# Moving the final addition of the softplus time step from VectorE to GpSimd, with new reuse waits and shorter VectorE pipelining in the first stage

A Trainium2 kernel in raw Bass, reviewed for correctness before it was run.

## The reference

~~~python
import numpy as np
import jax
import jax.numpy as jnp
def _softmax(x, axis=-1):
    return jax.nn.softmax(x, axis=axis)
def _gelu(x):
    return jax.nn.gelu(x, approximate=True)
def _silu(x):
    return jax.nn.silu(x)
def _sigmoid(x):
    return jax.nn.sigmoid(x)
def _layernorm(x, axis=-1, eps=1e-05):
    m = jnp.mean(x, axis=axis, keepdims=True)
    v = jnp.var(x, axis=axis, keepdims=True)
    return (x - m) / jnp.sqrt(v + eps)
def _scatter_add(tgt, idx, src, axis=0):
    return tgt.at[idx].add(src)
def _segment_sum(src, seg, n):
    return jax.ops.segment_sum(src, seg, n)
kernel_name = 'mk_early_fusion_d1_tok_img512_r4_073b1d'
def setup_inputs(seed: int=0):
    np.random.seed(seed)
    _w = jnp.asarray
    def _rec_inputs():
        import jax
        import jax.numpy as jnp
        _rk = jax.random.key(seed)
        x = -0.000178447 + 0.99995 * jax.random.normal(jax.random.fold_in(_rk, 1), (16, 3, 176, 208), jnp.float32)
        txt = -0.051393 + 1.14128 * jax.random.normal(jax.random.fold_in(_rk, 2), (16, 128, 128), jnp.float32)
        return (x, txt)
    x, txt = _rec_inputs()
    def _L0_tok_setup():
        import jax, jax.numpy as jnp
        import numpy as np
        P1, P2, C = (16, 16, 3)
        PW, PH = (176 // P1, 208 // P2)
        key = jax.random.key(seed)
        k1, k2, k3, k4, k5 = jax.random.split(key, 5)
        B, D = (64, 128)
        patch_dim = P1 * P2 * C
        return {'x': jax.random.normal(k1, (B, C, PW * P1, PH * P2), dtype=jnp.float32), 'W': jax.random.normal(k2, (D, patch_dim), dtype=jnp.float32) * 0.02, 'b': jax.random.normal(k3, (D,), dtype=jnp.float32) * 0.02, 'cls_token': jax.random.uniform(k4, (1, 1, D), dtype=jnp.float32), 'pos_emb': jax.random.normal(k5, (1, PW * PH + 1, 1), dtype=jnp.float32)}
    _L0_tok_all = _L0_tok_setup()
    _L0_tok_in = {k: v for k, v in _L0_tok_all.items() if k in ('W', 'b', 'cls_token', 'pos_emb')}
    del _L0_tok_all
    def _L0_attn_setup():
        import jax, jax.numpy as jnp
        import numpy as np
        B, T, DM = (2, 256, 128)
        DS, K = (16, 4)
        DI = DM * 2
        def _pscan(a, b):
            s = jnp.exp(jnp.cumsum(jnp.log(jnp.clip(a, 1e-06)), axis=1))
            return s * jnp.cumsum(b / (s + 1e-08), axis=1)
        def _forward(x, in_w, in_b, conv_w, conv_b, xp_w, xp_b, dt_w, dt_b, A_log, D_skip, out_w, out_b, ln_g, ln_b):
            res = x
            xz = x @ in_w.T + in_b
            x_, z = (xz[..., :DI], xz[..., DI:])
            xc = jax.lax.conv_general_dilated(x_.transpose(0, 2, 1), conv_w, window_strides=(1,), padding=[(K - 1, 0)], feature_group_count=DI, dimension_numbers=('NCH', 'OIH', 'NCH'))
            x_ = (xc + conv_b[None, :, None]).transpose(0, 2, 1)
            x_ = x_ * jax.nn.sigmoid(x_)
            bcd = x_ @ xp_w.T + xp_b
            B_s = bcd[..., :DS]
            C_s = bcd[..., DS:2 * DS]
            dt = jax.nn.softplus(bcd[..., 2 * DS:] @ dt_w.T + dt_b)
            A = -jnp.exp(A_log)
            dA = jnp.exp(dt[..., None] * A)
            dB = dt[..., None] * B_s[:, :, None, :]
            h = _pscan(dA, dB * x_[..., None])
            y = jnp.sum(h * C_s[:, :, None, :], axis=-1) + D_skip * x_
            o = y * (z * jax.nn.sigmoid(z)) @ out_w.T + out_b + res
            mu = jnp.mean(o, axis=-1, keepdims=True)
            var = jnp.mean(jnp.square(o - mu), axis=-1, keepdims=True)
            return (o - mu) / jnp.sqrt(var + 1e-05) * ln_g + ln_b
        key = jax.random.key(seed)
        ks = jax.random.split(key, 16)
        s = 0.02
        inp = {'x': jax.random.normal(ks[0], (B, T, DM), jnp.float32), 'in_w': jax.random.normal(ks[1], (2 * DI, DM), jnp.float32) * s, 'in_b': jnp.zeros((2 * DI,), jnp.float32), 'conv_w': jax.random.normal(ks[2], (DI, 1, K), jnp.float32) * s, 'conv_b': jnp.zeros((DI,), jnp.float32), 'xp_w': jax.random.normal(ks[3], (2 * DS + DI, DI), jnp.float32) * s, 'xp_b': jnp.zeros((2 * DS + DI,), jnp.float32), 'dt_w': jax.random.normal(ks[4], (DI, DI), jnp.float32) * s, 'dt_b': jnp.zeros((DI,), jnp.float32), 'A_log': jnp.log(jnp.broadcast_to(jnp.arange(1, DS + 1, dtype=jnp.float32)[None, :], (DI, DS))), 'D_skip': jnp.ones((DI,), jnp.float32), 'out_w': jax.random.normal(ks[5], (DM, DI), jnp.float32) * s, 'out_b': jnp.zeros((DM,), jnp.float32), 'ln_g': jnp.ones((DM,), jnp.float32), 'ln_b': jnp.zeros((DM,), jnp.float32)}
        return inp
    _L0_attn_all = _L0_attn_setup()
    _L0_attn_in = {k: v for k, v in _L0_attn_all.items() if k in ('in_w', 'in_b', 'conv_w', 'conv_b', 'xp_w', 'xp_b', 'dt_w', 'dt_b', 'A_log', 'D_skip', 'out_w', 'out_b', 'ln_g', 'ln_b')}
    del _L0_attn_all
    def _L0_ffn_setup():
        import jax, jax.numpy as jnp
        import numpy as np
        B, T, D = (4, 2048, 128)
        E, F, CAP = (8, 512, 1024)
        key = jax.random.key(seed)
        ks = jax.random.split(key, 6)
        s = 0.02
        return {'x': jax.random.normal(ks[0], (B, T, D), dtype=jnp.float32), 'Wr': jax.random.normal(ks[1], (D, E), dtype=jnp.float32) * s, 'W1': jax.random.normal(ks[2], (E, D, F), dtype=jnp.float32) * s, 'b1': jax.random.normal(ks[3], (E, F), dtype=jnp.float32) * s, 'W2': jax.random.normal(ks[4], (E, F, D), dtype=jnp.float32) * s, 'b2': jax.random.normal(ks[5], (E, D), dtype=jnp.float32) * s}
    _L0_ffn_all = _L0_ffn_setup()
    _L0_ffn_in = {k: v for k, v in _L0_ffn_all.items() if k in ('Wr', 'W1', 'b1', 'W2', 'b2')}
    del _L0_ffn_all
    return {'x': x, 'txt': txt, 'L0_tok_W': _L0_tok_in['W'], 'L0_tok_b': _L0_tok_in['b'], 'L0_tok_cls_token': _L0_tok_in['cls_token'], 'L0_tok_pos_emb': _L0_tok_in['pos_emb'], 'L0_attn_in_w': _L0_attn_in['in_w'], 'L0_attn_in_b': _L0_attn_in['in_b'], 'L0_attn_conv_w': _L0_attn_in['conv_w'], 'L0_attn_conv_b': _L0_attn_in['conv_b'], 'L0_attn_xp_w': _L0_attn_in['xp_w'], 'L0_attn_xp_b': _L0_attn_in['xp_b'], 'L0_attn_dt_w': _L0_attn_in['dt_w'], 'L0_attn_dt_b': _L0_attn_in['dt_b'], 'L0_attn_A_log': _L0_attn_in['A_log'], 'L0_attn_D_skip': _L0_attn_in['D_skip'], 'L0_attn_out_w': _L0_attn_in['out_w'], 'L0_attn_out_b': _L0_attn_in['out_b'], 'L0_attn_ln_g': _L0_attn_in['ln_g'], 'L0_attn_ln_b': _L0_attn_in['ln_b'], 'L0_ffn_Wr': _L0_ffn_in['Wr'], 'L0_ffn_W1': _L0_ffn_in['W1'], 'L0_ffn_b1': _L0_ffn_in['b1'], 'L0_ffn_W2': _L0_ffn_in['W2'], 'L0_ffn_b2': _L0_ffn_in['b2']}
def reference(x, txt, L0_tok_W, L0_tok_b, L0_tok_cls_token, L0_tok_pos_emb, L0_attn_in_w, L0_attn_in_b, L0_attn_conv_w, L0_attn_conv_b, L0_attn_xp_w, L0_attn_xp_b, L0_attn_dt_w, L0_attn_dt_b, L0_attn_A_log, L0_attn_D_skip, L0_attn_out_w, L0_attn_out_b, L0_attn_ln_g, L0_attn_ln_b, L0_ffn_Wr, L0_ffn_W1, L0_ffn_b1, L0_ffn_W2, L0_ffn_b2):
    import jax
    import jax.numpy as jnp
    def _L0_tok_ref(x, W, b, cls_token, pos_emb):
        import jax, jax.numpy as jnp
        import numpy as np
        P1, P2, C = (16, 16, 3)
        PW, PH = (176 // P1, 208 // P2)
        B = x.shape[0]
        patches = x.reshape(B, C, PW, P1, PH, P2)
        patches = patches.transpose(0, 2, 4, 3, 5, 1).reshape(B, PW * PH, P1 * P2 * C)
        proj = jnp.einsum('bnp,dp->bnd', patches, W) + b
        cls = jnp.broadcast_to(cls_token, (B, 1, cls_token.shape[-1]))
        out = jnp.concatenate([cls, proj], axis=1) + pos_emb
        return out
    def _L0_attn_ref(x, in_w, in_b, conv_w, conv_b, xp_w, xp_b, dt_w, dt_b, A_log, D_skip, out_w, out_b, ln_g, ln_b):
        import jax, jax.numpy as jnp
        import numpy as np
        B, T, DM = (2, 256, 128)
        DS, K = (16, 4)
        DI = DM * 2
        def _pscan(a, b):
            s = jnp.exp(jnp.cumsum(jnp.log(jnp.clip(a, 1e-06)), axis=1))
            return s * jnp.cumsum(b / (s + 1e-08), axis=1)
        def _forward(x, in_w, in_b, conv_w, conv_b, xp_w, xp_b, dt_w, dt_b, A_log, D_skip, out_w, out_b, ln_g, ln_b):
            res = x
            xz = x @ in_w.T + in_b
            x_, z = (xz[..., :DI], xz[..., DI:])
            xc = jax.lax.conv_general_dilated(x_.transpose(0, 2, 1), conv_w, window_strides=(1,), padding=[(K - 1, 0)], feature_group_count=DI, dimension_numbers=('NCH', 'OIH', 'NCH'))
            x_ = (xc + conv_b[None, :, None]).transpose(0, 2, 1)
            x_ = x_ * jax.nn.sigmoid(x_)
            bcd = x_ @ xp_w.T + xp_b
            B_s = bcd[..., :DS]
            C_s = bcd[..., DS:2 * DS]
            dt = jax.nn.softplus(bcd[..., 2 * DS:] @ dt_w.T + dt_b)
            A = -jnp.exp(A_log)
            dA = jnp.exp(dt[..., None] * A)
            dB = dt[..., None] * B_s[:, :, None, :]
            h = _pscan(dA, dB * x_[..., None])
            y = jnp.sum(h * C_s[:, :, None, :], axis=-1) + D_skip * x_
            o = y * (z * jax.nn.sigmoid(z)) @ out_w.T + out_b + res
            mu = jnp.mean(o, axis=-1, keepdims=True)
            var = jnp.mean(jnp.square(o - mu), axis=-1, keepdims=True)
            return (o - mu) / jnp.sqrt(var + 1e-05) * ln_g + ln_b
        return _forward(x, in_w, in_b, conv_w, conv_b, xp_w, xp_b, dt_w, dt_b, A_log, D_skip, out_w, out_b, ln_g, ln_b)
    def _L0_ffn_ref(x, Wr, W1, b1, W2, b2):
        import jax, jax.numpy as jnp
        import numpy as np
        B, T, D = (4, 2048, 128)
        E, F, CAP = (8, 512, 1024)
        Bb, Tt, Dd = x.shape
        N = Bb * Tt
        C = min(CAP, N)
        x_flat = x.reshape(N, Dd)
        logits = x_flat @ Wr
        probs = jax.nn.softmax(logits, axis=0)
        vals, idx = jax.lax.top_k(probs.T, C)
        selected = x_flat[idx]
        h = jax.nn.gelu(jnp.einsum('ecd,edf->ecf', selected, W1) + b1[:, None, :], approximate=False)
        out_e = jnp.einsum('ecf,efd->ecd', h, W2) + b2[:, None, :]
        weighted = vals[..., None] * out_e
        output = jnp.zeros_like(x_flat).at[idx.reshape(-1)].add(weighted.reshape(-1, Dd))
        return output.reshape(Bb, Tt, Dd)
    h = _L0_tok_ref(x, L0_tok_W, L0_tok_b, L0_tok_cls_token, L0_tok_pos_emb)
    h = jnp.concatenate([h, txt], axis=1)
    h = h + _L0_attn_ref(_layernorm(h, axis=-1), L0_attn_in_w, L0_attn_in_b, L0_attn_conv_w, L0_attn_conv_b, L0_attn_xp_w, L0_attn_xp_b, L0_attn_dt_w, L0_attn_dt_b, L0_attn_A_log, L0_attn_D_skip, L0_attn_out_w, L0_attn_out_b, L0_attn_ln_g, L0_attn_ln_b)
    h = h + _L0_ffn_ref(_layernorm(h, axis=-1), L0_ffn_Wr, L0_ffn_W1, L0_ffn_b1, L0_ffn_W2, L0_ffn_b2)
    return h
_drawn_inputs = setup_inputs
def setup_inputs(seed=0):
    import zlib
    import numpy as np
    out = dict(_drawn_inputs(seed))
    spreads = {'L0_attn_in_b': (0.0, 0.8),
     'L0_attn_conv_b': (0.0, 0.8),
     'L0_attn_xp_b': (0.0, 0.8),
     'L0_attn_dt_b': (0.0, 0.8),
     'L0_attn_D_skip': (1.0, 0.6),
     'L0_attn_out_b': (0.0, 0.497),
     'L0_attn_ln_g': (1.0, 0.2),
     'L0_attn_ln_b': (0.0, 0.1)}
    factors = {'L0_tok_b': 2.779,
     'L0_attn_in_w': 8.0,
     'L0_attn_conv_w': 8.0,
     'L0_attn_xp_w': 8.0,
     'L0_attn_dt_w': 8.0,
     'L0_attn_A_log': 8.0,
     'L0_attn_out_w': 8.0,
     'L0_ffn_Wr': 64.0,
     'L0_ffn_W1': 64.0,
     'L0_ffn_b1': 64.0,
     'L0_ffn_W2': 61.273,
     'L0_ffn_b2': 64.0}
    for name, (base, spread) in spreads.items():
        noise = np.random.default_rng([zlib.crc32(name.encode()), seed]).standard_normal(out[name].shape)
        drawn = base * np.exp(spread * noise) if base else spread * noise
        out[name] = jnp.asarray(drawn.astype(out[name].dtype))
    for name, factor in factors.items():
        out[name] = (out[name] * factor).astype(out[name].dtype)
    return out
~~~

## The kernel before

This version passed the check below.

Parts that the change does not touch are left out, as marked.

~~~python
from contextlib import ExitStack
import concourse.bass as bass
from concourse import mybir
ALU = mybir.AluOpType
ACT = mybir.ActivationFunctionType
AX = mybir.AxisListType
F32 = mybir.dt.float32
BF16 = mybir.dt.bfloat16
I32 = mybir.dt.int32
P = 128
B = 16
NPATCH = 143
TI = NPATCH + 1
T = TI + 128
KT = 6
NH = 2
NS = 16
KC = 4
E = 8
FT = 4
CAP = 1024
UNIT = 512
UNITS = E * CAP // UNIT
TPU = UNIT // P
NG = B * T // UNIT
SETS = 6
LOG_FLOOR = -13.815510557964274
LOG_EPS_HALF = 9.210340371976184
SERIES_BELOW = 1.0 / 128
KB = -(-T // P)
NBITS = 30
WAYS = 4
NSTEP = NBITS // 2
S_GONE = -104.0
RANGES = [(0, 16, 16), (16, 48, 8), (64, T - 64, 2)]
V_INB, V_CB, V_DTIN, V_DTB, V_D, V_OUTB, V_LNG, V_LNB, V_EPS, V_LE, V_B1 = 0, 4, 6, 8, 10, 12, 13, 14, 15, 16, 17
NV = V_B1 + E * FT
# ... lines 38 to 43 left out
def skewed(eng, head, tail):
# ... lines 45 to 55 left out
    tail(B - 1, 1, False)
def pipelined(eng, *steps):
    lag = max(g for _, g in steps)
    start = lag + 2 + lag % 2
# ... lines 60 to 69 left out
    for i in range(B, B + lag):
        turn(i)
def freed(eng, sem, b, back, per=1):
    if not isinstance(b, int):
        eng.wait_ge(sem, b * per + (1 - back) * per)
# ... lines 75 to 78 left out
def build_program(nc, patches, txt, tokw, tok_rows, tok_cols, vecs, inw, convw, xpw, xprow, xpb, dtw, alog, outw, wr,
                  w1, w2, b2, ident_c, sel_c, group_c, below_c, mean_c, steps_c, iota_c, place_c, out):
    h_save = nc.dram_tensor("h_save", [P, B, T], F32, kind="Internal").ap()
    x_rows = nc.dram_tensor("x_rows", [B * T, P], F32, kind="Internal").ap()
    with ExitStack() as ctx:
        def sb(name, shape, dt=F32):
            return ctx.enter_context(nc.sbuf_tensor(name, shape, dt))
        def sem(name):
            return ctx.enter_context(nc.semaphore(name))
        bank = [ctx.enter_context(nc.psum_tensor(f"bank{i}", [P, 512], F32)) for i in range(8)]
        WORK = 10952
# ... lines 90 to 92 left out
        xs = sb("xs", [P, B, NH, T])
        dt = sb("dt", [P, B, NH, T])
        dtx = sb("dtx", [P, B, NH, T])
        bc = sb("bc", [96, B, T], BF16)
# ... lines 97 to 126 left out
        hT = view(work, 0, B, T)
        oT = dt[:, :, :, :].rearrange("p b h t -> p (b h t)")[:, 0:B * T].rearrange("p (b t) -> p b t", b=B)
        class Scratch:
            def __init__(self, off=B * T):
# ... lines 131 to 141 left out
        def row(arr, b):
            return arr[:, bass.ds(b, 1), :].rearrange("p o t -> p (o t)")
        def both(arr, b):
            return arr[:, bass.ds(b, 1), :, :].rearrange("p o h t -> p (o h) t")
        stage_done = [sem(f"stage{k}_done") for k in range(3)]
# ... lines 147 to 149 left out
        passed = sem("passed")
        def apart(eng):
            eng.sem_inc(passed, 1)
        block = ctx.enter_context(nc.Block())
        class Norm:
# ... lines 155 to 159 left out
            def pe_mean(self, b, s):
                pe = nc.tensor
                pe.wait_ge(self.src_ok, b + 1)
                freed(pe, self.turn[0].cent, b, self.turn[1])
                pe.matmul(bank[5][:, 0:T], meanm[:, :], row(self.src, b), start=True, stop=True).then_inc(self.mean, 1)
            def pe_var(self, b, s):
                pe = nc.tensor
                pe.wait_ge(self.sq, b + 1)
                freed(pe, self.turn[0].log, b, self.turn[1])
                pe.matmul(bank[6][:, 0:T], meanm[:, :], self.sqb[s], start=True, stop=True).then_inc(self.var, 1)
            def act_square(self, b, s):
                act = nc.scalar
                act.wait_ge(self.cent, b + 1)
                freed(act, self.var, b, 2)
                act.activation(self.sqb[s], row(self.dst, b), ACT.Square).then_inc(self.sq, 1)
            def act_rstd(self, b, s):
# ... lines 176 to 179 left out
                act.wait_ge(self.log, b + 1)
                freed(act, self.out, b, 2)
                act.activation(self.rsb[s], self.logb[s], ACT.Exp, scale=-0.5).then_inc(self.rstd, 1)
            def dve_center(self, b, s):
                dve = nc.vector
                dve.wait_ge(self.mean, b + 1)
                dve.tensor_tensor(row(self.dst, b), row(self.src, b), bank[5][:, 0:T], ALU.subtract).then_inc(
                    self.cent, 1)
            def dve_scale(self, b, s):
                dve = nc.vector
                dve.wait_ge(self.rstd, b + 1)
# ... lines 191 to 193 left out
            sem(n) for n in ("consts_in", "late_in", "tok_mm", "tok_ev", "in_mm", "in_ev", "conv_tap", "conv_ok",
                             "c_exp", "c_log", "c_sig", "x_ok", "pads_ok", "nvec_ok", "negA_exp", "negA_ok",
                             "h_saved"))
        batch_in = [sem(f"batch_in{s}") for s in range(2)]
        m = Scratch()
        pat = [view(first, i * KT * TI, KT, TI) for i in range(2)]
        tokw_s = view(first, 2 * KT * TI, KT, P)
        dlog = [view(first, 2 * KT * TI + KT * P + i * NH * T, NH, T) for i in range(2)]
        tokr_s = m.take(P, rows=3)
        tokc_s = m.take(TI, rows=3)
        xpad = m.two(NH, T + KC - 1)
        norm_in = Norm("norm_in", hT, xn, tok_ev, m)
        EARLY = [(vec[:, :], vecs), (tokw_s, tokw), (tokr_s, tok_rows), (tokc_s, tok_cols), (meanm[:, :], mean_c),
                 (inw_s[:, :], inw), (convw_s[:, :], convw)]
        LATE = [(ident[:, :], ident_c), (xpw_s[:, :, :], xpw), (xprow_s[:, :, :], xprow), (xpb_s[:, :], xpb), (dtw_s[:, :, :], dtw),
                (negA[:, :, :], alog), (outw_s[:, :, :], outw), (wr_s[:, :], wr), (sel[:, :, :], sel_c), (group[:, :], group_c), (below[:, :], below_c),
                (steps[:, :, :], steps_c), (lowx[:, :], iota_c)]
        (w_mm, w_ev, bias_ok, xp_mm, bcf_ev, dt_mm, dt_abs, dt_exp, dt_log, dt_relu, dt_ser, dt_mask, dt_sel, dt_ok,
         dtx_ok, bc_rest, bc_q, bc_mid, bc_low, y_ok) = (sem(n) for n in (
             "w_mm", "w_ev", "bias_ok", "xp_mm", "bcf_ev", "dt_mm", "dt_abs", "dt_exp", "dt_log", "dt_relu",
             "dt_ser", "dt_mask", "dt_sel", "dt_ok", "dtx_ok", "bc_rest", "bc_q", "bc_mid", "bc_low", "y_ok"))
        drel = m.two(NH, T)
        dser, dmask = m.take(NH, T), m.take(NH, T, dtype=I32)
        bcf, bcr = m.two(T, rows=32), m.take(T, rows=32)
        bcq = m.two(T, rows=32, dtype=BF16)
        def steps_pe(pe):
            def setup():
                pe.wait_ge(late_in, 16 * len(LATE))
                for a in range(NH):
                    for k in range(NH):
                        mm = nc.tensor.matmul(bank[(4, 7)[a]][:, 0:NH * P], xprow_s[:, k, a * P:(a + 1) * P],
                                              dtw_s[:, k, :], start=(k == 0), stop=(k == NH - 1))
                    mm.then_inc(w_mm, 1)
                for h in range(NH):
                    for k in range(NH):
                        mm = nc.tensor.matmul(bank[1][:, h:h + 1], dtw_s[:, k, h * P:(h + 1) * P],
                                              vec[:, V_DTIN + k:V_DTIN + k + 1], start=(k == 0), stop=(k == NH - 1))
                mm.then_inc(w_mm, 1)
                pe.wait_ge(w_ev, NH)
                pe.wait_ge(bias_ok, 1)
            def rows(b, s):
                freed(pe, bcf_ev, b, 1)
                apart(pe)
                for k in range(NH):
                    mm = nc.tensor.matmul(bank[1][0:32, 0:T], xpw_s[:, k, :], both(xs, b)[:, k, :],
                                          start=(k == 0), stop=(k == NH - 1))
                mm.then_inc(xp_mm, 1)
            def steps(b, s):
                if isinstance(b, int) and b == 0:
                    setup()
                pe.wait_ge(x_ok, b + 1)
                freed(pe, dt_relu, b, 1, NH)
                for h in range(NH):
                    for k in range(NH):
                        mm = nc.tensor.matmul(bank[(4, 7)[h]][:, 0:T], wdt[:, k, h * P:(h + 1) * P],
                                              both(xs, b)[:, k, :], start=(k == 0), stop=(k == NH - 1))
                mm.then_inc(dt_mm, 1)
            return steps, rows
        def steps_act(act):
            def setup(b, s):
                if not (isinstance(b, int) and b == 0):
                    return
                act.wait_ge(late_in, 16 * len(LATE))
                nc.scalar.activation(negA[:, :, :], negA[:, :, :], ACT.Exp).then_inc(negA_exp, 1)
                for a in range(NH):
                    act.wait_ge(w_mm, a + 1)
                    nc.scalar.copy(wdt[:, a, :], bank[(4, 7)[a]][:, 0:NH * P]).then_inc(w_ev, 1)
                act.wait_ge(bias_ok, 1)
            def sp_a(b, s):
                act.wait_ge(dt_mm, b + 1)
                apart(act)
                for h in range(NH):
                    a = nc.scalar.activation(both(dt, b)[:, h, :], bank[(4, 7)[h]][:, 0:T], ACT.Abs,
                                             bias=dt_bias[:, h:h + 1])
                a.then_inc(dt_abs, 1)
            def sp_e(b, s):
                act.wait_ge(dt_abs, b + 1)
                apart(act)
                nc.scalar.activation(both(dt, b), both(dt, b), ACT.Exp, scale=-1.0).then_inc(dt_exp, 1)
            def sp_l(b, s):
                act.wait_ge(dt_exp, b + 1)
                freed(act, dt_ok, b, 2)
                apart(act)
                nc.scalar.activation(dlog[s], both(dt, b), ACT.Ln, bias=1.0).then_inc(dt_log, 1)
            def rows(b, s):
                act.wait_ge(xp_mm, b + 1)
                freed(act, bc_rest, b, 2)
                nc.scalar.activation(bcf[s], bank[1][0:32, 0:T], ACT.Identity, bias=xpb_s[:, :])
                nc.scalar.activation(row(bc, b)[0:32, :], bank[1][0:32, 0:T], ACT.Identity,
                                     bias=xpb_s[:, :]).then_inc(bcf_ev, 1)
            def middle(b, s):
                act.wait_ge(bc_q, b + 1)
                nc.scalar.copy(row(bc, b)[32:64, :], bcq[s]).then_inc(bc_mid, 1)
            def skip(b, s):
                act.wait_ge(dtx_ok, b + 1)
                for h in range(NH):
                    nc.scalar.activation(both(xs, b)[:, h, :], both(xs, b)[:, h, :], ACT.Copy,
                                         scale=vec[:, V_D + h:V_D + h + 1]).then_inc(y_ok, 1)
            return setup, sp_a, sp_e, sp_l, rows, middle, skip
        def steps_dve(dve):
            def setup(b, s):
                if not (isinstance(b, int) and b == 0):
                    return
                dve.wait_ge(w_mm, NH + 1)
                nc.vector.tensor_tensor(dt_bias[:, :], bank[1][:, 0:NH], vec[:, V_DTB:V_DTB + NH],
                                        ALU.add).then_inc(bias_ok, 1)
                dve.wait_ge(negA_exp, 1)
                nc.vector.tensor_scalar(negA[:, :, :], negA[:, :, :], -1.0, None, ALU.mult).then_inc(negA_ok, 1)
            def relu(b, s):
                dve.wait_ge(dt_abs, b + 1)
                for h in range(NH):
                    nc.vector.tensor_scalar(drel[s][:, h, :], bank[(4, 7)[h]][:, 0:T], dt_bias[:, h:h + 1], 0.0,
                                            ALU.add, ALU.max).then_inc(dt_relu, 1)
            def series(b, s):
                dve.wait_ge(dt_exp, b + 1)
                nc.vector.tensor_scalar(dser, both(dt, b), 1.0 / 3, -0.5, ALU.mult, ALU.add).then_inc(dt_ser, 1)
                nc.vector.tensor_scalar(dmask, both(dt, b), SERIES_BELOW, None, ALU.is_lt).then_inc(dt_mask, 1)
            def series_end(b, s):
                dve.wait_ge(dt_ser, 3 * b + 1)
                nc.vector.tensor_tensor(dser, dser, both(dt, b), ALU.mult).then_inc(dt_ser, 1)
                dve.wait_ge(dt_ser, 3 * b + 2)
                nc.vector.scalar_tensor_tensor(dser, dser, 1.0, both(dt, b), ALU.add, ALU.mult).then_inc(dt_ser, 1)
                dve.wait_ge(dt_ser, 3 * b + 3)
                dve.wait_ge(dt_mask, b + 1)
                dve.wait_ge(dt_log, b + 1)
                apart(dve)
                nc.vector.copy_predicated(dlog[s], dmask, dser).then_inc(dt_sel, 1)
            def total(b, s):
                dve.wait_ge(dt_sel, b + 1)
                dve.wait_ge(dt_relu, 2 * b + 2)
                nc.vector.tensor_tensor(both(dt, b), dlog[s], drel[s], ALU.add).then_inc(dt_ok, 1)
            return setup, relu, series, series_end, total
        def steps_pool(pool):
            def rests(b, s):
                pool.wait_ge(bcf_ev, b + 1)
                apart(pool)
                nc.gpsimd.tensor_tensor(bcr, bcf[s], row(bc, b)[0:32, :], ALU.subtract).then_inc(bc_rest, 1)
                pool.wait_ge(bc_rest, b + 1)
                freed(pool, bc_mid, b, 2)
                apart(pool)
                nc.gpsimd.tensor_copy(bcq[s], bcr).then_inc(bc_q, 1)
                pool.wait_ge(bc_q, b + 1)
                apart(pool)
                nc.gpsimd.tensor_tensor(row(bc, b)[64:96, :], bcr, bcq[s], ALU.subtract).then_inc(bc_low, 1)
                pool.wait_ge(bc_low, b + 1)
            def times_x(b, s):
                pool.wait_ge(dt_ok, b + 1)
                apart(pool)
                nc.gpsimd.tensor_tensor(both(dtx, b), both(dt, b), both(xs, b), ALU.mult).then_inc(dtx_ok, 1)
            return rests, times_x
        def start_sync(sp):
            def load(b, s, first):
                if not first:
                    sp.wait_ge(tok_mm, b - 1)
                sp.dma_start(pat[s], patches[bass.ds(b, 1)].rearrange("o p k n -> (o p) k n")).then_inc(
                    batch_in[s], 16)
                sp.dma_start(row(hT, b)[:, TI:T], txt[:, bass.ds(b, 1), :].rearrange("p o t -> p (o t)")).then_inc(
                    batch_in[s], 16)
            each_batch(sp, load)
        def start_pe(pe):
            pe.wait_ge(consts_in, 16 * len(EARLY))
            def tok(b, s):
                freed(pe, tok_ev, b, 1)
                nc.tensor.matmul(bank[0][:, 0:TI], tokr_s, tokc_s, start=True, stop=False)
                pe.wait_ge(batch_in[s], b * 16 + (32 - 16 * s))
                for k in range(KT):
                    mm = nc.tensor.matmul(bank[0][:, 0:TI], tokw_s[:, k, :], pat[s][:, k, :], start=False,
                                          stop=(k == KT - 1))
                mm.then_inc(tok_mm, 1)
            def inproj(b, s):
                pe.wait_ge(norm_in.out, b + 1)
                freed(pe, in_ev, b, 1)
                for h in range(NH):
                    mm = nc.tensor.matmul(bank[2 + h][:, 0:T],
                                          inw_s[:, h * P:(h + 1) * P], row(xn, b), start=True, stop=True)
                mm.then_inc(in_mm, 1)
            steps, rows = steps_pe(pe)
            pipelined(pe, (norm_in.pe_mean, 1), (tok, 0), (inproj, 2), (norm_in.pe_var, 1), (steps, 5), (rows, 5))
        def start_act(act):
            for dst, src in EARLY:
                act.dma_start(dst, src).then_inc(consts_in, 16)
            nc.scalar.preload_act_table_set("natural_log_exp_and_others")
            act.wait_ge(consts_in, 16 * len(EARLY))
            act.wait_ge(nvec_ok, 1)
            def evict(b, s):
                act.wait_ge(tok_mm, b + 1)
                nc.scalar.copy(row(hT, b)[:, 0:TI], bank[0][:, 0:TI]).then_inc(tok_ev, 1)
            def pad(b, s):
                act.wait_ge(in_mm, b + 1)
                freed(act, conv_ok, b, 2)
                for h in range(NH):
                    a = nc.scalar.activation(xpad[s][:, h, KC - 1:], bank[2 + h][:, 0:T], ACT.Identity, bias=vec[:, V_INB + h:V_INB + h + 1])
                a.then_inc(in_ev, 1)
            def c_e(b, s):
                act.wait_ge(conv_ok, b + 1)
                apart(act)
                nc.scalar.activation(both(dtx, b), both(xs, b), ACT.Exp, scale=-1.0).then_inc(c_exp, 1)
            def c_l(b, s):
                act.wait_ge(c_exp, b + 1)
                apart(act)
                nc.scalar.activation(both(dtx, b), both(dtx, b), ACT.Ln, bias=1.0).then_inc(c_log, 1)
            def c_s(b, s):
                act.wait_ge(c_log, b + 1)
                apart(act)
                nc.scalar.activation(both(dtx, b), both(dtx, b), ACT.Exp, scale=-1.0).then_inc(c_sig, 1)
            setup, sp_a, sp_e, sp_l, rows, middle, skip = steps_act(act)
            pipelined(act, (c_e, 4), (norm_in.act_square, 1), (c_l, 4), (evict, 0), (c_s, 4), (pad, 2),
                      (norm_in.act_rstd, 1), (setup, 5), (sp_a, 5), (rows, 5), (sp_e, 5), (middle, 7), (sp_l, 5),
                      (skip, 8))
        def start_dve(dve):
            for s in range(2):
                nc.vector.memset(xpad[s][:, :, 0:KC - 1], 0.0).then_inc(pads_ok, 1)
            dve.wait_ge(consts_in, 16 * len(EARLY))
            nc.vector.tensor_scalar(nvec[:, :], vec[:, V_INB:V_INB + 2 * NH], -1.0, None, ALU.mult).then_inc(nvec_ok, 1)
            dve.wait_ge(pads_ok, 2)
            def conv(b, s):
                dve.wait_ge(in_ev, b + 1)
                for k in range(KC):
                    for h in range(NH):
                        tap = convw_s[:, h * KC + k:h * KC + k + 1]
                        x_k, to = xpad[s][:, h, k:k + T], both(xs, b)[:, h, :]
                        if k == 0:
                            a = nc.vector.tensor_scalar(to, x_k, tap, vec[:, V_CB + h:V_CB + h + 1], ALU.mult,
                                                        ALU.add)
                        else:
                            dve.wait_ge(conv_tap, b * 7 + (NH * k + h - 1))
                            a = nc.vector.scalar_tensor_tensor(to, x_k, tap, to, ALU.mult, ALU.add)
                        a.then_inc(conv_ok if k == KC - 1 and h == NH - 1 else conv_tap, 1)
            setup, relu, series, series_end, total = steps_dve(dve)
            pipelined(dve, (relu, 6), (norm_in.dve_scale, 2), (norm_in.dve_center, 1), (total, 7), (series, 6),
                      (series_end, 6), (conv, 3), (setup, 5))
        def start_pool(pool):
            for dst, src in LATE:
                pool.dma_start(dst, src).then_inc(late_in, 16)
            def silu(b, s):
                pool.wait_ge(c_sig, b + 1)
                apart(pool)
                nc.gpsimd.tensor_tensor(both(xs, b), both(xs, b), both(dtx, b), ALU.mult).then_inc(x_ok, 1)
            rests, times_x = steps_pool(pool)
            pipelined(pool, (silu, 4), (rests, 6), (times_x, 7))
        TILE = max(NH * g * (1 + tl) for _, tl, g in RANGES)
        m = Scratch(0)
        s_mask, s_u = m.take(TILE), m.take(TILE)
        s_a, s_L, s_w = m.two(TILE), m.two(TILE), m.two(TILE)
        s_c = m.two(512)
        carryL, carryH = m.take(NS, B * NH), m.take(NS, B * NH)
        s_max, s_dead, ones_c = m.take(NS), m.take(NS), m.take(1)
        alive = [m.take(NS, rows=1, dtype=I32) for _ in RANGES]
        alive4 = [m.take(NS // 4, rows=1, dtype=I32) for _ in RANGES]
        S = {n: sem(f"scan_{n}") for n in ("bmm", "cmm", "ccopy", "clip", "logsum", "logtail", "decay", "gate", "src",
                                           "inp", "state", "tail", "out", "added")}
        OF = {"pe": ("bmm", "cmm"), "act": ("ccopy", "decay", "gate"), "pool": ("out", "added"),
              "dve": ("clip", "logsum", "logtail", "src", "inp", "state", "tail")}
        s_zero, s_pads, s_skip, s_flag, s_count = (
            sem(n) for n in ("scan_zero", "scan_pads", "scan_skip", "scan_flag", "scan_count"))
        LAST = len(RANGES) - 1
        def tiles_before(r):
            return sum(B // gb * NS for _, _, gb in RANGES[:r])
        def scan_starts(eng, who):
            for n in OF[who]:
                eng.sem_inc(S[n], 2)
        def until(eng, name, k):
            eng.wait_ge(S[name], k + 3)
        class Tile:
            def __init__(self, r, n, g, s):
                self.t0, self.tl, self.gb = RANGES[r]
                self.carried, self.carries = r > 0, r < LAST
                self.k = tiles_before(r) + n * (B // self.gb) + g
                self.g, self.n, self.s = g, n, s
                self.segs = self.gb * NH
            def flat(self, buf):
                return buf[:, 0:self.segs * (1 + self.tl)]
            def seg(self, buf):
                return self.flat(buf).rearrange("p (s t) -> p s t", s=self.segs)
            def body(self, buf):
                return self.seg(buf)[:, :, 1:]
            def body_bh(self, buf):
                return self.seg(buf).rearrange("p (b h) t -> p b h t", h=NH)[:, :, :, 1:]
            def array(self, arr):
                return arr[:, bass.ds(self.g * self.gb, self.gb), :, self.t0:self.t0 + self.tl]
            def rows_bc(self):
                return bc[:, bass.ds(self.g * self.gb, self.gb), self.t0:self.t0 + self.tl]
            def per_token(self, ap):
                return ap[:, 0:self.gb * self.tl].rearrange("p (b o t) -> p b o t", b=self.gb, o=1).to_broadcast(
                    [P, self.gb, NH, self.tl])
            def carry(self, arr):
                return arr[:, bass.ds(self.n, 1), bass.ds(self.g * self.segs, self.segs)].rearrange("p o s -> p (o s)")
        def tiles(eng, who, before_range, turn):
            def run(r, tile, count):
                turn(tile(0, 0), None)
                if count > 2:
                    with eng.Fori(0, count // 2 - 1) as i:
                        for s in range(2):
                            turn(tile(i * 2 + s + 1, 1 - s), tile(i * 2 + s, s))
                turn(tile(count - 1, 1), tile(count - 2, 0))
                turn(None, tile(count - 1, 1))
            before_range(0)
            run(0, lambda n, s: Tile(0, n, 0, s), NS)
            for r in range(1, len(RANGES)):
                before_range(r)
                eng.wait_ge(s_flag, 2 * r)
                groups = B // RANGES[r][2]
                def skip(states):
                    eng.drain().then_inc(s_skip, 1)
                    for name in OF[who]:
                        eng.sem_inc(S[name], states * groups)
                with eng.Fori(0, NS // 4) as q:
                    with eng.If(eng.value_load(alive4[r][0:1, bass.ds(q, 1)], min_val=0, max_val=P) != 0):
                        with eng.Fori(0, 4) as j:
                            n = eng.snap(q * 4 + j)
                            with eng.If(eng.value_load(alive[r][0:1, bass.ds(n, 1)], min_val=0, max_val=P) != 0):
                                run(r, lambda g, s: Tile(r, n, g, s), groups)
                            with eng.Else():
                                skip(1)
                    with eng.Else():
                        skip(4)
        def scan_pe(pe):
            scan_starts(pe, "pe")
            def count_dead(r):
                if r:
                    pe.wait_ge(s_count, 2 * r - 1)
                    nc.tensor.matmul(bank[4][0:1, 0:NS], ones_c, s_dead, start=True, stop=True).then_inc(s_count, 1)
            def spread(x):
                n = x.gb * x.tl
                until(pe, "src", x.k - 2)
                nc.tensor.matmul(bank[x.s][:, 0:n], sel[:, bass.ds(x.n, 1), :].rearrange("p o m -> p (o m)"),
                                 x.rows_bc(), start=True, stop=True).then_inc(S["bmm"], 1)
                until(pe, "ccopy", x.k - 2)
                nc.tensor.matmul(bank[2 + x.s][:, 0:n],
                                 sel[:, bass.ds(x.n + NS, 1), :].rearrange("p o m -> p (o m)"),
                                 x.rows_bc(), start=True, stop=True).then_inc(S["cmm"], 1)
            tiles(pe, "pe", count_dead, lambda h, t: h and spread(h))
        def scan_act(act):
            scan_starts(act, "act")
            act.wait_ge(h_saved, 16)
            def head(x):
                until(act, "clip", x.k)
                until(act, "state", x.k - 2)
                nc.scalar.activation(x.body(s_a[x.s]), x.body(s_u), ACT.Exp).then_inc(S["decay"], 1)
                until(act, "logtail" if x.carries else "logsum", x.k)
                nc.scalar.activation(x.flat(s_L[x.s]), x.flat(s_L[x.s]), ACT.Tanh, scale=0.5,
                                     bias=vec[:, V_LE:V_LE + 1]).then_inc(S["gate"], 1)
                until(act, "cmm", x.k)
                until(act, "out", x.k - 2)
                nc.scalar.copy(s_c[x.s][:, 0:x.gb * x.tl], bank[2 + x.s][:, 0:x.gb * x.tl]).then_inc(S["ccopy"], 1)
            tiles(act, "act", nothing, lambda h, t: h and head(h))
        def scan_dve(dve):
            scan_starts(dve, "dve")
            dve.wait_ge(h_saved, 16)
            def before_range(r):
# ... lines 544 to 562 left out
            def clip(x):
# ... lines 564 to 568 left out
                for h in range(NH):
                    a = nc.vector.tensor_scalar(x.body_bh(s_u)[:, :, h, :], x.array(dt)[:, :, h, :],
                                                negA[:, h, bass.ds(x.n, 1)], LOG_FLOOR, ALU.mult, ALU.max)
                a.then_inc(S["clip"], 1)
# ... lines 573 to 614 left out
        def scan_pool(pool):
            scan_starts(pool, "pool")
            def sum_up(x):
                until(pool, "tail" if x.carries else "state", x.k)
                until(pool, "ccopy", x.k)
                apart(pool)
                nc.gpsimd.tensor_tensor(x.body_bh(s_w[x.s]), x.body_bh(s_w[x.s]), x.per_token(s_c[x.s]),
                                        ALU.mult).then_inc(S["out"], 1)
                until(pool, "out", x.k)
                until(pool, "added", x.k - 1)
                apart(pool)
                nc.gpsimd.tensor_tensor(x.array(xs), x.array(xs), x.body_bh(s_w[x.s]), ALU.add).then_inc(S["added"], 1)
            tiles(pool, "pool", nothing, lambda h, t: t and sum_up(t))
        (z_mm, z_exp, z_log, z_sig, z_gate, yz_ok, o_mm, o_ok, aff_ok, h2_ok, lg_mm, lg_ev, h_back) = (
# ... lines 629 to 631 left out
        zsig = m.two(NH, T)
        lg = view(dt[:, :, :, :].rearrange("p b h t -> p (b h t)"), B * T, B, T, rows=E)
        norm1, norm2 = Norm("norm_blk", oT, oT, o_ok, m), Norm("norm_moe", hT, xn, h2_ok, m)
        norm1.turn, norm2.turn = (norm2, 2), (norm1, -1)
        def block_pe(pe):
            def z(b, s):
                freed(pe, z_gate, b, 2)
                for h in range(NH):
                    mm = nc.tensor.matmul(bank[2 * s + h][:, 0:T], inw_s[:, (NH + h) * P:(NH + h + 1) * P],
                                          row(xn, b), start=True, stop=True)
                mm.then_inc(z_mm, 1)
            def outproj(b, s):
                pe.wait_ge(yz_ok, b + 1)
                freed(pe, o_ok, b, 1)
                for k in range(NH):
                    mm = nc.tensor.matmul(bank[4][:, 0:T], outw_s[:, k, :], both(dtx, b)[:, k, :],
                                          start=(k == 0), stop=(k == NH - 1))
                mm.then_inc(o_mm, 1)
            def logits(b, s):
                pe.wait_ge(norm2.out, b + 1)
                freed(pe, lg_ev, b, 1)
                nc.tensor.matmul(bank[7][0:E, 0:T], wr_s[:, :], row(xn, b), start=True, stop=True).then_inc(lg_mm, 1)
            pipelined(pe, (norm1.pe_mean, 4), (outproj, 3), (z, 0), (norm2.pe_mean, 5), (norm1.pe_var, 4),
                      (logits, 6), (norm2.pe_var, 5))
        def block_act(act):
            nc.scalar.preload_act_table_set("natural_log_exp_and_others")
            def z_e(b, s):
                act.wait_ge(z_mm, b + 1)
                freed(act, z_gate, b, 2)
                for h in range(NH):
                    a = nc.scalar.activation(zsig[s][:, h, :], bank[2 * s + h][:, 0:T], ACT.Exp, scale=-1.0,
# ... lines 663 to 670 left out
            def logits(b, s):
                act.wait_ge(lg_mm, b + 1)
                nc.scalar.copy(row(lg, b), bank[7][0:E, 0:T]).then_inc(lg_ev, 1)
            pipelined(act, (norm1.act_square, 4), (z_s, 1), (z_e, 0), (norm2.act_square, 5), (norm1.act_rstd, 4),
                      (z_l, 0), (logits, 6), (norm2.act_rstd, 5))
        def block_dve(dve):
            def gate(b, s):
                dve.wait_ge(z_sig, b + 1)
                for h in range(NH):
                    a = nc.vector.scalar_tensor_tensor(both(dtx, b)[:, h, :], bank[2 * s + h][:, 0:T],
                                                       vec[:, V_INB + NH + h:V_INB + NH + h + 1], zsig[s][:, h, :],
                                                       ALU.add, ALU.mult)
# ... lines 683 to 687 left out
            def residual(b, s):
                dve.wait_ge(o_mm, b + 1)
                nc.vector.scalar_tensor_tensor(row(oT, b), bank[4][:, 0:T], vec[:, V_OUTB:V_OUTB + 1],
                                               row(xn, b), ALU.add, ALU.add).then_inc(o_ok, 1)
            pipelined(dve, (norm1.dve_scale, 5), (affine, 5), (norm1.dve_center, 4), (gate, 2), (norm2.dve_scale, 6),
                      (residual, 3), (norm2.dve_center, 5))
        def block_pool(pool):
            def add(b, s):
                pool.wait_ge(aff_ok, b + 1)
                apart(pool)
                nc.gpsimd.tensor_tensor(row(hT, b), row(hT, b), row(oT, b), ALU.add).then_inc(h2_ok, 1)
            def gate_y(b, s):
                pool.wait_ge(z_gate, b + 1)
                apart(pool)
                nc.gpsimd.tensor_tensor(both(dtx, b), both(dtx, b), both(xs, b), ALU.mult).then_inc(yz_ok, 1)
            pool.wait_ge(h_back, 16)
            pipelined(pool, (add, 5), (gate_y, 2))
        bigx = xs[:, :, :, :].rearrange("p b h t -> p (b h t)")
        bigd = dt[:, :, :, :].rearrange("p b h t -> p (b h t)")
        bigy = dtx[:, :, :, :].rearrange("p b h t -> p (b h t)")
        lg_moved, rt_thr, rt_pe, rt_dve, rt_act, place_in, b2_in, w_in = (
# ... lines 709 to 717 left out
        C_MAX, C_NEG, C_SUM, C_INV, C_CNT, C_GT, C_EQ = range(7)
        C_CAND, C_COUNTS, C_THR = 8, 12, 19
# ... lines 720 to 746 left out
        NGA = NG + 1
        EARLY_G = 1
# ... lines 749 to 751 left out
        def group_cp(pool, i, n=UNIT):
            for a in "xh":
                if not (isinstance(i, int) and i == 0):
                    pool.wait_ge(t_mm[a], i)
                    apart(pool)
                nc.gpsimd.tensor_copy(tin[a][:, 0:n], source[a][:, bass.ds(i * UNIT, n)]).then_inc(t_cp[a], 1)
        def group_mm(pe, a, i, n=UNIT):
            pe.wait_ge(t_cp[a], i + 1)
# ... lines 760 to 786 left out
        R_BITS = 8
        R_END = R_BITS + 5 * NSTEP
# ... lines 789 to 827 left out
        RT_SLOTS = 3 + NSTEP + 3
# ... lines 829 to 836 left out
        def route_dve(dve):
# ... lines 838 to 857 left out
            PER = 5
# ... lines 859 to 920 left out
        C = {n: sem(f"slot_{n}") for n in ("hi", "lo", "told", "mm", "cp", "tr", "sum", "idx")}
        M = {n: sem(f"moe_{n}") for n in ("tr", "xe", "hid", "gelu", "out", "bias", "scaled")}
# ... lines 923 to 1125 left out
        def _(dve):
# ... lines 1127 to 1131 left out
            moe_dve(dve)
        @block.gpsimd
        def _(pool):
            for k, stage in enumerate((start_pool, lambda e: (e.wait_ge(h_saved, 16), scan_pool(e)),
# ... lines 1136 to 1140 left out
def kernel(x, txt, L0_tok_W, L0_tok_b, L0_tok_cls_token, L0_tok_pos_emb, L0_attn_in_w, L0_attn_in_b, L0_attn_conv_w,
# ... lines 1142 to 1173 left out
    arrays = {
# ... lines 1175 to 1200 left out
        "iota_c": np.tile(np.arange(P), (P, 1)).astype(ml_dtypes.bfloat16),
        "place_c": place.reshape(P, -1).astype(ml_dtypes.bfloat16),
        "steps_c": np.tile(bits[1::2, None] * np.arange(1, WAYS, dtype=np.int32), (P, 1, 1)),
# ... lines 1204 to 1206 left out
    for name, a in arrays.items():
        ins[name + "_in"] = np.ascontiguousarray(a)
        aps[name] = nc.dram_tensor(name + "_in", a.shape, mybir.dt.from_np(a.dtype), kind="ExternalInput").ap()
    out = nc.dram_tensor("out", (B * T, P), F32, kind="ExternalOutput").ap()
# ... lines 1211 to 1214 left out
~~~

## The change

The first stage builds dt as softplus, adding a logarithm part (`dlog`) to a rectified part (`drel`). The change takes that addition, `total`, off the busy VectorE and runs it on GpSimd ahead of `times_x`, its consumer. VectorE then guards its scratch buffers with semaphores: `relu` waits for the sum two batches back, and `series` waits for the previous predicated copy. VectorE's deepest pipeline lag falls from 7 to 6.

~~~diff
--- before.py
+++ after.py
@@ -300,12 +300,14 @@
                 dve.wait_ge(negA_exp, 1)
                 nc.vector.tensor_scalar(negA[:, :, :], negA[:, :, :], -1.0, None, ALU.mult).then_inc(negA_ok, 1)
             def relu(b, s):
                 dve.wait_ge(dt_abs, b + 1)
+                freed(dve, dt_ok, b, 2)
                 for h in range(NH):
                     nc.vector.tensor_scalar(drel[s][:, h, :], bank[(4, 7)[h]][:, 0:T], dt_bias[:, h:h + 1], 0.0,
                                             ALU.add, ALU.max).then_inc(dt_relu, 1)
             def series(b, s):
+                freed(dve, dt_sel, b, 1)
                 dve.wait_ge(dt_exp, b + 1)
                 nc.vector.tensor_scalar(dser, both(dt, b), 1.0 / 3, -0.5, ALU.mult, ALU.add).then_inc(dt_ser, 1)
                 nc.vector.tensor_scalar(dmask, both(dt, b), SERIES_BELOW, None, ALU.is_lt).then_inc(dt_mask, 1)
             def series_end(b, s):
@@ -317,13 +319,9 @@
                 dve.wait_ge(dt_mask, b + 1)
                 dve.wait_ge(dt_log, b + 1)
                 apart(dve)
                 nc.vector.copy_predicated(dlog[s], dmask, dser).then_inc(dt_sel, 1)
-            def total(b, s):
-                dve.wait_ge(dt_sel, b + 1)
-                dve.wait_ge(dt_relu, 2 * b + 2)
-                nc.vector.tensor_tensor(both(dt, b), dlog[s], drel[s], ALU.add).then_inc(dt_ok, 1)
-            return setup, relu, series, series_end, total
+            return setup, relu, series, series_end
         def steps_pool(pool):
             def rests(b, s):
                 pool.wait_ge(bcf_ev, b + 1)
                 apart(pool)
@@ -335,13 +333,18 @@
                 pool.wait_ge(bc_q, b + 1)
                 apart(pool)
                 nc.gpsimd.tensor_tensor(row(bc, b)[64:96, :], bcr, bcq[s], ALU.subtract).then_inc(bc_low, 1)
                 pool.wait_ge(bc_low, b + 1)
+            def total(b, s):
+                pool.wait_ge(dt_sel, b + 1)
+                pool.wait_ge(dt_relu, NH * b + NH)
+                apart(pool)
+                nc.gpsimd.tensor_tensor(both(dt, b), dlog[s], drel[s], ALU.add).then_inc(dt_ok, 1)
             def times_x(b, s):
                 pool.wait_ge(dt_ok, b + 1)
                 apart(pool)
                 nc.gpsimd.tensor_tensor(both(dtx, b), both(dt, b), both(xs, b), ALU.mult).then_inc(dtx_ok, 1)
-            return rests, times_x
+            return rests, total, times_x
         def start_sync(sp):
             def load(b, s, first):
                 if not first:
                     sp.wait_ge(tok_mm, b - 1)
@@ -418,20 +421,20 @@
                         else:
                             dve.wait_ge(conv_tap, b * 7 + (NH * k + h - 1))
                             a = nc.vector.scalar_tensor_tensor(to, x_k, tap, to, ALU.mult, ALU.add)
                         a.then_inc(conv_ok if k == KC - 1 and h == NH - 1 else conv_tap, 1)
-            setup, relu, series, series_end, total = steps_dve(dve)
-            pipelined(dve, (relu, 6), (norm_in.dve_scale, 2), (norm_in.dve_center, 1), (total, 7), (series, 6),
+            setup, relu, series, series_end = steps_dve(dve)
+            pipelined(dve, (relu, 6), (norm_in.dve_scale, 2), (norm_in.dve_center, 1), (series, 6),
                       (series_end, 6), (conv, 3), (setup, 5))
         def start_pool(pool):
             for dst, src in LATE:
                 pool.dma_start(dst, src).then_inc(late_in, 16)
             def silu(b, s):
                 pool.wait_ge(c_sig, b + 1)
                 apart(pool)
                 nc.gpsimd.tensor_tensor(both(xs, b), both(xs, b), both(dtx, b), ALU.mult).then_inc(x_ok, 1)
-            rests, times_x = steps_pool(pool)
-            pipelined(pool, (silu, 4), (rests, 6), (times_x, 7))
+            rests, total, times_x = steps_pool(pool)
+            pipelined(pool, (silu, 4), (total, 7), (rests, 6), (times_x, 7))
         TILE = max(NH * g * (1 + tl) for _, tl, g in RANGES)
         m = Scratch(0)
         s_mask, s_u = m.take(TILE), m.take(TILE)
         s_a, s_L, s_w = m.two(TILE), m.two(TILE), m.two(TILE)
~~~

## The check

The check is the build for the chip, then a run in the instruction-level simulator with its race detector on. The run must end, and the outputs must be finite and agree with the reference within bounds. The ways it can end:

A. it passes
B. a data race: two accesses to the same memory (SBUF, PSUM or DRAM) that nothing orders, a PSUM bank conflict among them
C. a semaphore race: a wait that different increments can meet, or an increment or clear that is not ordered with a wait and can change what the wait sees
D. deadlock or hang: instructions wait on each other for ever, whether the build finds the cycle, the simulator stops, or the run times out
E. NaN or inf turns up in an output or on the way
F. wrong values: finite, but they differ from the reference by more than the check allows
G. a read of memory that was never written or still holds another tile's data, or an access out of bounds
H. the build refuses the kernel: no space, an operand or instruction that the hardware rules do not allow, or a check of the builder such as low-precision accumulation
I. the chip stops the program with an error

## The review, before the run

**`drel[s]`, two buffers.** This has the highest risk, because writer and reader used to share an engine. `relu(b)` on VectorE writes it and `total(b)` on GpSimd reads it.
- Read after write: `pool.wait_ge(dt_relu, NH * b + NH)`. `relu` increments twice per batch, so batch b ends at 2b+2, which matches.
- Reuse: `freed(dve, dt_ok, b, 2)` waits for b−1. `total(b-2)` raises `dt_ok` to exactly b−1. Safe.

**`dlog[s]`, two buffers.** ACT's Ln writes it, VectorE's `copy_predicated` patches it after `dt_log`, and GpSimd reads it after `dt_sel >= b+1`. ACT's existing `freed(act, dt_ok, b, 2)` still covers reuse, now with GpSimd as the incrementer.

**`dser` and `dmask`, single buffers.** The removed `total` waited on `dt_sel` between `series_end(b-1)` and `series(b)`. The new `freed(dve, dt_sel, b, 1)` waits for b, which is the completion of `copy_predicated(b-1)`. The `dt_ser` chain 3b+1, 3b+2, 3b+3 is unchanged.

**`both(dt, b)`.** `total` overwrites the exponential that ACT's Ln and three VectorE reads use.
- `dt_sel` comes from `copy_predicated`, which waited for `dt_ser` 3b+3, `dt_mask` b+1 and `dt_log` b+1, so every earlier read is finished.
- `times_x` waits for `dt_ok >= b+1` although it is on the same engine. The Trainium skill's "GPSIMD Engine Reference" says consecutive Pool instructions are no barrier between its cores; the wait covers this too.

**Scan stage reading dt.** VectorE now reads data that GpSimd wrote. `dtx` was already written later by the same GpSimd stage, and the stage passes through `h_saved` and the stage semaphores. The barrier lines are not shown, but each batch's `times_x` follows its `total`.

**PSUM.** `total` touches only SBUF, as GpSimd must. Banks 4 and 7 keep their order: PE, `dt_mm`, ACT's Abs, `dt_abs`, `relu`, `dt_relu`, PE. No new access reaches a bank.

**Deadlock.** This place deserves the least trust, since there is a new VectorE-to-GpSimd-to-VectorE loop.
- In VectorE turn i, `relu(i-6)` needs `total(i-8)`, in GpSimd turn i−1.
- That turn first runs `silu(i-5)`, which needs `c_s(i-5)` from ACT turn i−1, ahead of that turn's Ln. It also needs `series_end(i-8)` from VectorE turn i−2.
- ACT's Ln for batch b, in turn b+5, needs `total(b-2)` in GpSimd turn b+5. That sits behind `silu(b+1)`, fed by `c_s(b+1)` earlier in the same ACT turn, and `series_end(b-2)` from VectorE turn b+4.
- GpSimd's `rests(i-6)` now sits behind `total(i-7)`, which needs `series_end(i-7)` in VectorE turn i−1. ACT's `middle(i-7)` uses `rests(i-7)` from GpSimd turn i−1.
- PE's `steps(i-5)` needs `relu(i-6)`, the first VectorE step of turn i, which depends only on turn i−1. No cycle remains.

**Loop geometry.** VectorE's lag is now 6, so `start = 8`. Turns 8 to 15 form four pairs, and the epilogue runs turns 16 to 21, ending with batch 15 of `relu` and `series_end`. The smallest symbolic b at lag 6 is 2, so the `dt_ok` wait is at least 1. Even `start` preserves parity. The one-time `setup` at turn 5 stays in the integer prologue. GpSimd keeps lag 7 and reaches batch 15 in turn 22. The block stage already uses lag 6.

**Semaphore ownership.** `dt_ok` has one incrementing engine, GpSimd, with 16 increments. `dt_sel` and `dt_relu` remain VectorE's alone. No wait can be met by a competing engine's increment.

**Build and numerics.** All three operands are fp32 `[128, 2, 272]`, the same form as `times_x`. No storage or semaphore is added. The arithmetic is the same fp32 add. Both callers unpack the changed return tuples correctly.

Chances: A 93%, B 2%, C 1%, D 2%, E 0.3%, F 0.5%, G 0.4%, H 0.7%, I 0.1%.

Forecast: A.

## The result

The version passed the check.

## An earlier try

An earlier version of this change failed with a data race:

~~~text
RaceCondition: Single-core race (core 0)
WRITE(work) without proper synchronization with prior op READ(work) which is DVE instruction #263, but this WRITE is only synchronized with DVE instructions through #262.
Prior Instruction I-4155 : DVE CopyPredicated out=[dt.float32@first_set+3040:[[3584, 128], [1, 544]]] in=[dt.int32@work_set+8988:[[10952, 128], [1, 544]], dt.float32@work_set+8444:[[10952, 128], [1, 544]]]  update:S[dt_sel]++1
Current Instruction I-4161 : DVE TensorScalarPtr wait:S[dt_exp]>=15 out=[dt.float32@work_set+8444:[[10952, 128], [1, 544]]] in=[dt.float32@dt_set+7616:[[8704, 128], [1, 544]], 0.3333333333333333, -0.5] op0=AluOpType.mult reverse0=False op1=AluOpType.add reverse1=False apply_transpose=False is_tensor_scalar_addr=False is_scalar_tensor_tensor=False is_tensor_tensor_scan=False negate_second_output=False  update:S[dt_ser]++1
~~~

From that version to this one:

~~~diff
--- before.py
+++ after.py
@@ -300,18 +300,19 @@
                 dve.wait_ge(negA_exp, 1)
                 nc.vector.tensor_scalar(negA[:, :, :], negA[:, :, :], -1.0, None, ALU.mult).then_inc(negA_ok, 1)
             def relu(b, s):
                 dve.wait_ge(dt_abs, b + 1)
                 freed(dve, dt_ok, b, 2)
                 for h in range(NH):
                     nc.vector.tensor_scalar(drel[s][:, h, :], bank[(4, 7)[h]][:, 0:T], dt_bias[:, h:h + 1], 0.0,
                                             ALU.add, ALU.max).then_inc(dt_relu, 1)
             def series(b, s):
+                freed(dve, dt_sel, b, 1)
                 dve.wait_ge(dt_exp, b + 1)
                 nc.vector.tensor_scalar(dser, both(dt, b), 1.0 / 3, -0.5, ALU.mult, ALU.add).then_inc(dt_ser, 1)
                 nc.vector.tensor_scalar(dmask, both(dt, b), SERIES_BELOW, None, ALU.is_lt).then_inc(dt_mask, 1)
             def series_end(b, s):
                 dve.wait_ge(dt_ser, 3 * b + 1)
                 nc.vector.tensor_tensor(dser, dser, both(dt, b), ALU.mult).then_inc(dt_ser, 1)
                 dve.wait_ge(dt_ser, 3 * b + 2)
                 nc.vector.scalar_tensor_tensor(dser, dser, 1.0, both(dt, b), ALU.add, ALU.mult).then_inc(dt_ser, 1)
                 dve.wait_ge(dt_ser, 3 * b + 3)
~~~

## Which parts matter

Each of these was run through the same check:

- the change without its part at lines 304 to 304 (from `for h in range(NH):`) of the kernel before: failed with a data race ("RaceCondition: Single-core race (core 0) / WRITE(work) without proper synchronization with prior op READ(work) which is Pool instruction #26, but this WRITE is only synchronized with Pool instructions through #21. / Prior Instruction I-5597 :  PL TensorTensor out=[dt.float32@dt_set:[[8704, 128], [1, 544]]] in=[dt.float32@first_set+2496:[[3584, 128], [1, 544]], dt.float32@work_set+7356:[[10952, 128], [1, 544]]] op=AluOpType.add  update:S[dt_ok]++1")
- the change without its part at lines 321 to 325 (from `def total(b, s):`) of the kernel before: was refused by the build ("ValueError: too many values to unpack (expected 4) /   line 1218, in kernel: build_program(nc, **aps, out=out) /   line 1132, in build_program: @block.vector")

## Why

The change moves `total` to GpSimd. That removes two things VectorE got for free: `total` ran on the engine that writes `drel`, where the waits of `series_end` on `dt_ser`, issued after it, covered its read before the next `relu`, and its `dt_sel` wait stood between two uses of `dser`. The two new `freed` lines replace them, and the runs shown decide both.

**`drel[s]`, read by GpSimd and rewritten by VectorE.** `relu(b)` writes the slot that `total(b-2)` reads.
- The order comes from `freed(dve, dt_ok, b, 2)`. For a symbolic `b` this is `wait_ge(dt_ok, b - 1)`, and `total(b-2)` brings `dt_ok` to exactly b−1.
- Without that line the check reported a WRITE to `work` against a GpSimd TensorTensor that reads `first_set+2496` and `work_set+7356` and writes `dt_set` at offset 0.
- Offset 0 of `dt` is batch 0, and 2496 = 2·6·144 + 6·128 is `dlog[0]`, so the reader is `total(0)`. Offset 7356 is `drel[0]`, because two slots of 544 end at 8444, where `dser` starts. The next writer in code order is `relu(2)`; the message as printed does not name it.

**`dser` and `dmask`, one buffer each.** `copy_predicated(b-1)` reads both, then `series(b)` rewrites them on the same engine.
- In the old VectorE order, `total(b-1)` ran before `series(b)` in the same turn. It waited on `dt_sel >= b`, so it covered this reuse.
- The earlier try differs from the passing version only in lacking `freed(dve, dt_sel, b, 1)`. It raced with CopyPredicated as reader and the first `series` instruction as writer of `work_set+8444`.
- The writer waits for `dt_exp>=15` and reads `dt_set+7616` = 14·544, so b = 14. The reader writes `first_set+3040`, which is `dlog[1]`, an odd batch.

The batch number fits the pipeline. `conv` has lag 3, so `conv(15)` runs in turn 18 after that turn's `series_end(12)`. Its waits on `conv_tap` name later VectorE instructions, and so cover the earlier CopyPredicated. In turn 19, `series_end(13)` is followed by no `conv`. In turn 20, `series(14)` is the first `series` with nothing behind it to cover the copy. The report agrees: VectorE is synchronized through #262 and the copy is #263. That `conv` hid the gap in earlier turns is a deduction from code order and this message; no run isolates it.

**`dlog[s]` and `both(dt, b)`.** `total` waits on `dt_sel >= b + 1`. The copy that raises it has waited for `dt_ser` 3b+3, `dt_mask` b+1 and `dt_log` b+1, so ACT's Ln and every VectorE read of the exponential are finished before the overwrite. ACT refills `dlog[s]` behind `freed(act, dt_ok, b, 2)`. Dropping `total`'s `dt_sel` wait would let GpSimd read an unpatched `dlog`; not run.

**`drel`, read after write.** `relu` increments `dt_relu` twice per batch, so batch b ends at 2b+2 = `NH * b + NH`. A wait for 2b+1 would name the first half alone; the `dt_sel` wait, raised by a copy that VectorE issues after both halves of `relu(b)`, may still cover the second; not run.

**`times_x` after `total`.** Both now run on GpSimd, and `pool.wait_ge(dt_ok, b + 1)` stays. The Trainium skill's "GPSIMD Engine Reference" warns of a Pool instruction that reads partitions a different core wrote; these two work elementwise on the same partitions, so that page does not settle whether the wait is needed here. It states the order outright, and dropping it was not run.

**Termination.** `relu(b)` stands in VectorE turn b+6; `total(b-2)` stands in GpSimd turn b+5 and needs `series_end(b-2)` from VectorE turn b+4. Each of these steps points to an earlier turn.

The run that kept the old `total` definition failed only on unpacking four names from five. It says nothing about ordering.

## On a chip

The pass does not show whether the move makes the stage faster: the Trainium skill's "SBUF — State Buffer" page says a VectorE instruction with two SBUF inputs and a GpSimd instruction that reads SBUF exclude each other, and `total` is now such a GpSimd read. On correctness, the waits shown order each reuse traced above by semaphore rather than by timing; no chip run is shown.

## The review in hindsight

The review was right, and the deciding steps were its entries on `drel[s]` and on `dser`/`dmask`. It asked what the removed `total` had ordered besides its own data, found "The removed `total` waited on `dt_sel` between `series_end(b-1)` and `series(b)`", and matched each lost order with one of the two new `freed` lines by count. The earlier try and the left-out run fail at exactly these two places.

One small flaw: it speaks of "three VectorE reads" of the exponential, but four instructions read `both(dt, b)`: the two `tensor_scalar` in `series`, and the `tensor_tensor` and `scalar_tensor_tensor` in `series_end`. The waits it lists cover all four, so the conclusion stands. It also gave deadlock the least trust, while the runs show the margin lay in buffer reuse, which it had ranked first and closed.

## What to carry to other kernels

When an instruction moves to another engine, list every wait that moves with it and ask which other reuse on the old engine that wait was covering; a wait on a completed copy may protect a scratch buffer that the moved instruction never touches. Check the drain turns of a software pipeline separately, since waits of another step may cover a gap in the steady turns and vanish at the end, as the report at batch 14 suggests. For a double-buffered slot whose reader left the engine, check that the writer is ordered behind the reader of two trips back, and count any wait on the reader's semaphore against its increments.
